# A change to a kernel

A Trainium2 kernel in raw Bass. Each change is traced through the code before it is run; then its result is given, and at the end why.

## The inputs

From the reference program:

~~~python
kernel_name = 'mk_seq_preln_d2_jaxref_r8_110f9f'
~~~

The reference program's inputs, by name, type and shape:

~~~text
L0_attn_hidden_states: float32 [2, 512, 512]
L0_attn_wq: float32 [4096, 512]
L0_attn_wk: float32 [1024, 512]
L0_attn_wv: float32 [1024, 512]
L0_attn_wo: float32 [512, 4096]
L0_ffn_gate_t: int32 [1792, 512]
L0_ffn_up_t: int32 [1792, 512]
L0_ffn_down_t: int32 [512, 1792]
L0_ffn_gate_s: float32 [1792]
L0_ffn_up_s: float32 [1792]
L0_ffn_down_s: float32 [512]
L1_attn_w_qkv: float32 [1536, 512]
L1_attn_b_qkv: float32 [1536]
L1_attn_w_out: float32 [512, 512]
L1_attn_b_out: float32 [512]
L1_ffn_A: float32 [64, 16, 512]
L1_ffn_B: float32 [64, 512, 16]
L1_ffn_Wr: float32 [64, 512]
~~~

## The kernel

This version passes the check below. Parts that the changes do not touch are left out, as marked.

~~~python
from contextlib import ExitStack
import numpy as np
import concourse.bass as bass
from concourse import mybir
P = 128
F32 = mybir.dt.float32
F32R = mybir.dt.float32r
I32 = mybir.dt.int32
ALU = mybir.AluOpType
ACT = mybir.ActivationFunctionType
BATCH, SEQ, D = 2, 512, 512
TOK = BATCH * SEQ
NT = TOK // P
DC = D // P
QT = SEQ // P
HEADS0, KV0, HD0 = 32, 8, 128
PER_KV = HEADS0 // KV0
# ... lines 18 to 22 left out
EPS = 1e-5
# ... lines 24 to 27 left out
class Model:
    def __init__(self, dram, x, ident, xT_hi, xT_lo, ident_in, ln_loaded, ln_semaphores, stats, moments):
        self.dram, self.x, self.ident = dram, x, ident
        self.xT_hi, self.xT_lo = xT_hi, xT_lo
        self.ident_in, self.ln_loaded, self.ln_semaphores = ident_in, ln_loaded, ln_semaphores
        self.stats, self.moments = stats, moments
def wait(engine, semaphore, value):
    if isinstance(value, int) and value <= 0:
        return
    engine.wait_ge(semaphore, value)
# ... lines 38 to 41 left out
LN_SEMAPHORES = ("stats_done", "moments_done", "var_done", "root_done", "inverse_done", "normal_done",
                 "turned_done", "hi_done", "lo_done")
def take_moments(nc, dve, m, number, t):
    stats_done, moments_done = m.ln_semaphores[:2]
    nc.vector.bn_stats(m.stats[:, t, :], m.x[:, t, :]).then_inc(stats_done, 1)
    dve.wait_ge(stats_done, number * NT + t + 1)
    nc.vector.bn_aggr(m.moments[:, t, :], m.stats[:, t, :]).then_inc(moments_done, 1)
class LayerNorm:
    def __init__(self, nc, m, ctx, number, normal, turned, load=None):
        self.nc, self.m, self.load, self.normal, self.turned = nc, m, load, normal, turned
        self.before, self.tiles_before = number, number * NT
# ... lines 53 to 116 stand in the diff
ROTATIONS = [x for x in PROJECTIONS if x[1] != "values"]
OUTPUTS = [x for s in range(GROUP) for x in
           ([(s, "out", 0), (s, "out", 1)] if SIDE[s] == "out" else []) + [(s, "attend", 0)]]
def attention0_phase(nc, m):
    dram = m.dram
    with ExitStack() as ctx:
        def sb(what, shape, dt=F32):
            return ctx.enter_context(nc.sbuf_tensor(f"a0_{what}", shape, dt))
        def pair(what, shape):
            return sb(f"{what}_hi", shape, F32R), sb(f"{what}_lo", shape, F32R)
        def sem(what):
            return ctx.enter_context(nc.semaphore(f"a0_{what}"))
        raw = sb("raw", [P, SLOTS, 512])
        zeros = sb("zeros", [P, 512])
        wq = pair("wq", [P, PER_KV, DC, HD0])
        wk = pair("wk", [P, DC, HD0])
        wv = pair("wv", [P, DC, HD0])
        wo = pair("wo", [P, PER_KV, D])
        keys = pair("keys", [P, BATCH, SEQ])
        values_turned = sb("values_turned", [P, SEQ])
        values = pair("values", [P, BATCH, QT, HD0])
        query = pair("query", [P, 4, SEQ])
# ... lines 139 to 146 left out
        total = sb("total", [P, 2, QT])
        inverse = sb("inverse", [P, 2, QT])
        probsT = pair("probsT", [P, 2, SEQ])
        attended = pair("attended", [P, BATCH, PER_KV, SEQ])
        ps_proj = ctx.enter_context(nc.psum_tensor("a0_ps_proj", [P, 2, 512], F32))
# ... lines 152 to 157 left out
        query_made, keys_made, values_made = sem("query_made"), sem("keys_made"), sem("values_made")
        rotation_scaled, rotation_added = sem("rotation_scaled"), sem("rotation_added")
        rotation_hi, rotation_split = sem("rotation_hi"), sem("rotation_split")
        values_copied, values_placed = sem("values_copied"), sem("values_placed")
        values_hi, values_split = sem("values_hi"), sem("values_split")
        score_made, first_scaled, score_masked = sem("score_made"), sem("first_scaled"), sem("score_masked")
        exp_done, total_inverted, probs_ready = sem("exp_done"), sem("total_inverted"), sem("probs_ready")
        turned, turned_hi, turned_split = sem("turned"), sem("turned_hi"), sem("turned_split")
        attend_made, attended_hi, attended_split = sem("attend_made"), sem("attended_hi"), sem("attended_split")
# ... lines 167 to 175 left out
        def values_count(g, s):
            return 2 * g + (2 if s == 1 else 3)
# ... lines 178 to 196 left out
        def projection_bank(g, s, what):
            return PROJECTIONS.index((s, what)) % 2
        def wait_projection_bank(pe, g, s, what):
            at = PROJECTIONS.index((s, what)) - 2
            gb = g if at >= 0 else g - 1
            sb_, before = PROJECTIONS[at]
# ... lines 203 to 206 left out
            else:
                wait(pe, rotation_scaled, rotation(gb, sb_, before))
        def wait_output_bank(pe, g, s, what, half):
            at = OUTPUTS.index((s, what, half)) - 2
            gb = g
            while True:
                if at < 0:
                    at, gb = at + len(OUTPUTS), gb - 1
                sb_, before, hb = OUTPUTS[at]
                if isinstance(gb, int) and gb < 0:
                    return
                if present(gb, sb_, before):
                    break
                at -= 2
            if before == "out":
                wait(pe, out_added, out_count(gb, sb_, hb))
            else:
                wait(pe, attended_split, GROUP * gb + sb_ + 1)
        norm = LayerNorm(nc, m, ctx, 0, [probs[:, k // 2, k % 2 * D:(k % 2 + 1) * D] for k in range(4)],
                         [ps[:, k, :] for ps in (ps_turn, ps_score) for k in range(2)], load=dram["x"])
# ... lines 227 to 239 stand in the diff
                wait(sp, piece_split, c - SLOTS + 1)
                fetch(c, what, which, 0)
            def group(g, last):
                for c, (what, which, _) in enumerate(PIECES):
                    if last and what != "wo":
                        continue
                    number = len(FIRST_PIECES) + c
                    done = len([x for x in PIECES[:c] if x[0] == "wo"]) if last else c
                    if last:
                        wait(sp, piece_split, len(FIRST_PIECES) + len(PIECES) * g + done)
                    else:
                        wait(sp, piece_split, len(PIECES) * g + number - SLOTS + 1)
# ... lines 252 to 256 left out
        def _(pool):
# ... lines 258 to 260 left out
            def split(number, count, landed, what, which):
                slot = number % SLOTS
                hi, lo = targets[what]
                if what in ("wq", "wo"):
                    hi, lo = hi[:, which], lo[:, which]
                if what == "wo":
                    src = raw[:, slot, :]
                else:
                    src = raw[:, slot, :].rearrange("p (c n) -> p c n", c=DC)
                    if what in ("wk", "wv"):
                        hi, lo = hi[:], lo[:]
                pool.wait_ge(raw_in[slot], 16 * landed)
                zero = zeros[:] if what == "wo" else zeros[:].rearrange("p (c n) -> p c n", c=DC)
                nc.gpsimd.tensor_tensor(hi, src, zero, ALU.add).then_inc(piece_hi, 1)
                pool.wait_ge(piece_hi, count + 1)
                nc.gpsimd.tensor_tensor(lo, src, hi.bitcast(F32), ALU.subtract).then_inc(piece_split, 1)
# ... lines 277 to 306 left out
            def group(g, last):
                for s in range(GROUP):
# ... lines 309 to 312 left out
                    for c, (what, which, step) in enumerate(PIECES):
# ... lines 314 to 317 left out
                        before = (2 if slot == 0 else 1) + len([x for x in range(c) if (len(FIRST_PIECES) + x) % SLOTS == slot])
                        if last:
                            done = len([x for x in PIECES[:c] if x[0] == "wo"])
                            before = (2 if slot == 0 else 1) + len(
# ... lines 322 to 325 left out
                        split(number, len(FIRST_PIECES) + len(PIECES) * g + done, 2 * g + before + 1, what, which)
                    if SIDE[s] == "keys" and present(g, s, "keys"):
                        split_rotated(g, s, "keys")
                    if present(g, s, "query"):
                        add_rotation(rotation(g, s, "query"))
            group(0, False)
            with pool.Fori(1, KV0 - 1) as g:
                group(g, False)
# ... lines 334 to 340 stand in the diff
                u = (s + 3) % GROUP
                b, j = u // PER_KV, u % PER_KV
                bank = projection_bank(g, s, "query")
                gq = g if s + 3 < GROUP else g + 1
                if chunks[0] == 0:
                    wait_projection_bank(pe, g, s, "query")
                    wait(pe, piece_split, weights_ready("wq", j, gq))
                for c in chunks:
                    last = product(nc, ps_proj[:, bank, :], (wq[0][:, j, c, :], wq[1][:, j, c, :]),
                                   (xT(m.xT_hi, c, b * SEQ, SEQ), xT(m.xT_lo, c, b * SEQ, SEQ)), c == 0, c == DC - 1)
                if chunks[-1] == DC - 1:
                    last.then_inc(query_made, 1)
# ... lines 353 to 360 left out
            def make_keys(g, s):
                b = 1 if s < 4 else 0
                bank = projection_bank(g, s, "keys")
                wait_projection_bank(pe, g, s, "keys")
                wait(pe, piece_split, weights_ready("wk", 0, g if b else g + 1))
                for c in range(DC):
                    last = product(nc, ps_proj[:, bank, :], (wk[0][:, c, :], wk[1][:, c, :]),
                                   (xT(m.xT_hi, c, b * SEQ, SEQ), xT(m.xT_lo, c, b * SEQ, SEQ)), c == 0, c == DC - 1)
                last.then_inc(keys_made, 1)
            def make_values(g, s):
                b = 1 if s < 4 else 0
                bank = projection_bank(g, s, "values")
                wait_projection_bank(pe, g, s, "values")
                wait(pe, piece_split, weights_ready("wv", 0, g if b else g + 1))
                for c in range(DC):
                    last = product(nc, ps_proj[:, bank, :], (wv[0][:, c, :], wv[1][:, c, :]),
                                   (xT(m.xT_hi, c, b * SEQ, SEQ), xT(m.xT_lo, c, b * SEQ, SEQ)), c == 0, c == DC - 1)
                last.then_inc(values_made, 1)
            def place_values(g, s):
                wait(pe, values_copied, values_count(g, s))
                for t in range(QT):
                    last = nc.tensor.transpose(ps_proj[:, projection_bank(g, s, "values"), t * P:(t + 1) * P],
                                               values_turned[:, t * P:(t + 1) * P], m.ident[:])
                last.then_inc(values_placed, 1)
            def score(g, s, i):
                u = (s + 1) % GROUP
                gu = g if s + 1 < GROUP else g + 1
                n = GROUP * gu + u
                b = u // PER_KV
                if i == 0:
                    wait(pe, rotation_split, query_rotation(gu, u))
                    if u == 0:
                        wait(pe, rotation_split, rotation(gu - 1, 4, "keys"))
                    elif u == PER_KV:
                        wait(pe, rotation_split, rotation(gu, 0, "keys"))
                wait(pe, score_masked, 4 * n + i - 1)
                q = (query[0][:, u % 4, i * P:(i + 1) * P], query[1][:, u % 4, i * P:(i + 1) * P])
                k = (keys[0][:, b, 0:P * (i + 1)], keys[1][:, b, 0:P * (i + 1)])
                product(nc, ps_score[:, i % 2, 0:P * (i + 1)], q, k, True, True).then_inc(score_made, 1)
# ... lines 400 to 434 left out
            def step(g, s):
# ... lines 436 to 455 left out
                if SIDE[s] == "values" and present(g, s, "values"):
                    place_values(g, s)
# ... lines 458 to 461 left out
                    turn(n, s, 3)
                if present(g, s, "query"):
                    make_query(g, s, [2, 3])
# ... lines 465 to 472 stand in the diff
                for s in range(GROUP):
                    step(g, s)
            for s in range(GROUP):
                step(KV0 - 1, s)
            for s in range(4):
                step(KV0, s)
# ... lines 479 to 485 stand in the diff
                slot = (s + 1) % 2
                at, w = SCORE_AT[i], P * (i + 1)
                dve.wait_ge(score_made, 4 * n + i + 1)
                if i > 0:
                    dve.sem_inc(wait_passed, 1)
                src = ps_score[:, i % 2, 0:w]
                if i == 0:
                    wait(dve, turned, 4 * (n - 1))
                    nc.vector.tensor_tensor(first_tile[:], src, unscale[:], ALU.mult).then_inc(first_scaled, 1)
                    dve.wait_ge(first_scaled, n + 1)
                    dve.sem_inc(wait_passed, 1)
                    src = first_tile[:]
                nc.vector.tensor_tensor_reduce(
                    out=probs[:, slot, at:at + w], in0=src, in1=causal[:, SEQ - w:SEQ], scale=-float(HD0) ** -0.5,
                    scalar=-LOWEST, op0=ALU.add, op1=ALU.min, accum_out=least[:, slot, i:i + 1]).then_inc(score_masked, 1)
            def split_turned(g, s, t):
# ... lines 502 to 504 left out
                nc.vector.tensor_tensor(probsT[1][:, t % 2, 0:w], ps_turn[:, t % 2, 0:w],
                                        probsT[0][:, t % 2, 0:w].bitcast(F32), ALU.subtract).then_inc(turned_split, 1)
            def rotate(g, s, what):
                bank = projection_bank(g, s, what)
                src = ps_proj[:, bank, :]
                cos, sin = (cos_q, sin_q) if what == "query" else (cos_k, sin_k)
                if what == "query":
                    dve.wait_ge(query_made, GROUP * g + s + 4)
                else:
                    dve.wait_ge(keys_made, 2 * g + (2 if s == 0 else 3))
                wait(dve, rotation_added, rotation(g, s, what) - 1)
# ... lines 516 to 521 stand in the diff
                    mask(g, s, 0)
                    mask(g, s, 1)
                if present(g, s, "attend"):
# ... lines 525 to 528 left out
                if side == "out":
                    b = 1 if s < 4 else 0
                    for h in range(2):
                        t = b * QT + 2 * (s % 2) + h
                        count = out_count(g, s, h)
                        dve.wait_ge(out_made, count)
                        wait(dve, out_added, count - QT)
                        nc.vector.tensor_tensor(m.x[:, t, :], ps_out[:, OUTPUTS.index((s, "out", h)) % 2, :],
                                                m.x[:, t, :], ALU.add).then_inc(out_added, 1)
                        if last_steps:
                            dve.wait_ge(out_added, count)
                            take_moments(nc, dve, m, 1, t)
                elif last_steps and s == 0:
                    dve.wait_ge(out_added, out_count(KV0 - 1, 7, 1))
                    for t in range(QT):
                        take_moments(nc, dve, m, 1, t)
                if present(g, s, "score"):
                    mask(g, s, 2)
                    mask(g, s, 3)
                if side == "keys":
                    rotate(g, s, "keys")
# ... lines 550 to 564 stand in the diff
                    b, j = s // PER_KV, s % PER_KV
# ... lines 566 to 573 stand in the diff
                for s in range(GROUP):
                    step(g, s)
            for s in range(GROUP):
                step(KV0 - 1, s)
            for s in range(4):
# ... lines 579 to 585 stand in the diff
                tile = probs[:, slot, SCORE_AT[i]:SCORE_AT[i + 1]]
                act.wait_ge(score_masked, 4 * n + i + 1)
                nc.scalar.activation(tile, tile, ACT.Exp, bias=least[:, slot, i:i + 1], scale=-1.0,
                                     accum_out=total[:, slot, i:i + 1]).then_inc(exp_done, 1)
            def round_turned(g, s, t):
                n = GROUP * g + s
                w = SEQ - t * P
                act.wait_ge(turned, 4 * n + t + 1)
                wait(act, attend_made, 4 * n + t - 1)
                nc.scalar.copy(probsT[0][:, t % 2, 0:w], ps_turn[:, t % 2, 0:w]).then_inc(turned_hi, 1)
            def round_rotated(g, s, what):
                act.wait_ge(rotation_added, rotation(g, s, what))
                if what == "query":
                    hi = query[0][:, (s + 3) % 4, :]
                    wait(act, score_made, 4 * (GROUP * g + s + 3 - 4) + 4)
                else:
                    b = 1 if s < 4 else 0
# ... lines 603 to 608 stand in the diff
                    exponent(g, s, 0)
                    exponent(g, s, 1)
                if present(g, s, "attend"):
                    round_turned(g, s, 0)
# ... lines 613 to 620 stand in the diff
                    exponent(g, s, 2)
                    exponent(g, s, 3)
                if present(g, s, "attend"):
# ... lines 624 to 634 stand in the diff
                    slot = (s + 1) % 2
                    act.wait_ge(total_inverted, n + 2)
                    for i in range(QT):
                        tile = probs[:, slot, SCORE_AT[i]:SCORE_AT[i + 1]]
                        nc.scalar.activation(tile, tile, ACT.Copy, scale=inverse[:, slot, i:i + 1]).then_inc(probs_ready, 1)
                if present(g, s, "attend"):
                    b, j = s // PER_KV, s % PER_KV
                    act.wait_ge(attend_made, 4 * n + 4)
# ... lines 643 to 650 stand in the diff
                for s in range(GROUP):
                    step(g, s)
            for s in range(GROUP):
                step(KV0 - 1, s)
def ffn0_phase(nc, m):
    dram = m.dram
    with ExitStack() as ctx:
        def sb(what, shape, dt=F32):
            return ctx.enter_context(nc.sbuf_tensor(f"f0_{what}", shape, dt))
        def pair(what, shape):
            return sb(f"{what}_hi", shape, F32R), sb(f"{what}_lo", shape, F32R)
        def sem(what):
            return ctx.enter_context(nc.semaphore(f"f0_{what}"))
# ... lines 664 to 684 left out
        norm = LayerNorm(nc, m, ctx, 1, [x[:, k, :] for x in (hidden, silu) for k in range(2)],
# ... lines 686 to 688 left out
        def _(sp):
# ... lines 690 to 692 left out
            def fetch(f, k):
                wait(sp, weights_split, 3 * f - 3)
                for w, name in enumerate(("gate", "up", "down")):
                    sp.dma_start(raw[:, k, w, :], dram[name][f]).then_inc(raw_in[k][w], 16)
# ... lines 697 to 701 left out
        def split_hi(act, f, k, use):
            for w, hi in enumerate((gate[0][:, k], up[0][:, k], down[0][:, f, :])):
# ... lines 704 to 709 left out
                nc.scalar.copy(hi, src).then_inc(weights_hi, 1)
        def split_lo(dve, f, k):
            for w, (hi, lo) in enumerate(((gate[0][:, k], gate[1][:, k]), (up[0][:, k], up[1][:, k]),
                                          (down[0][:, f, :], down[1][:, f, :]))):
                src = raw[:, k, w, :]
                if w < 2:
                    src = src.rearrange("p (c n) -> p c n", c=DC)
                dve.wait_ge(weights_hi, 3 * f + w + 1)
# ... lines 718 to 724 stand in the diff
                    split_hi(act, f + 1, 1 - k, use + k)
                for b in range(BATCH):
                    q = 2 * f + b
# ... lines 728 to 738 left out
                    nc.scalar.copy(hi, hidden[:, b, :]).then_inc(hidden_hi, 1)
# ... lines 740 to 747 left out
        def _(dve):
# ... lines 749 to 787 left out
        def _(pe):
# ... lines 789 to 799 left out
            def add_to_sums(f, k, first=False, last=False):
                pe.wait_ge(hidden_split, 2 * f + 1)
                for t in range(QT):
                    at = slice(t * P, (t + 1) * P)
                    mm = product(nc, ps_out[:, t, :], (hidden0[0][:, k, at], hidden0[1][:, k, at]),
                                 (down[0][:, f, :], down[1][:, f, :]), first, last)
                    if last:
# ... lines 807 to 813 stand in the diff
            add_to_sums(0, 0, first=True)
            make(1, 1, 1)
            with pe.Fori(1, FC // 2) as i:
# ... lines 817 to 829 left out
HPC = P // HD1
# ... lines 831 to 838 left out
def attention1_phase(nc, m):
    dram = m.dram
    with ExitStack() as ctx:
        def sb(what, shape, dt=F32):
            return ctx.enter_context(nc.sbuf_tensor(f"a1_{what}", shape, dt))
        def pair(what, shape):
            return sb(f"{what}_hi", shape, F32R), sb(f"{what}_lo", shape, F32R)
        def sem(what):
            return ctx.enter_context(nc.semaphore(f"a1_{what}"))
        raw = sb("raw", [P, 4, 512])
        zeros = sb("zeros", [P, 512])
        wq, wk, wv = pair("wq", [P, DC, P]), pair("wk", [P, DC, P]), pair("wv", [P, DC, P])
# ... lines 851 to 855 left out
        query, keys = pair("query", [P, SEQ]), pair("keys", [P, SEQ])
        stacked_q = sb("stacked_q", [P, BATCH, PAIRS, 2, SEQ], F32R)
        stacked_k = sb("stacked_k", [P, BATCH, PAIRS, SEQ], F32R)
        values_turned = sb("values_turned", [P, SEQ])
        values = sb("values", [P, BATCH, QT, HPC, 2, HD1], F32R)
# ... lines 861 to 863 left out
        total = sb("total", [P, 2, QT, 4])
        inverse = sb("inverse", [P, QT, 4])
# ... lines 866 to 875 left out
        raw_in = [sem(f"{w}_in") for w in ("wq", "wk", "wv", "wo")]
# ... lines 877 to 882 left out
        operand_hi, operand_split, values_hi = sem("operand_hi"), sem("operand_split"), sem("values_hi")
        score_made, score_masked, exp_done = sem("score_made"), sem("score_masked"), sem("exp_done")
        turned, turned_hi, turned_split, attend_made = sem("turned"), sem("turned_hi"), sem("turned_split"), sem("attend_made")
        total_inverted, attend_summed, result_made = sem("total_inverted"), sem("attend_summed"), sem("result_made")
# ... lines 887 to 939 left out
        norm = LayerNorm(nc, m, ctx, 2, [probs[:, k, 0:D] for k in range(4)],
# ... lines 941 to 943 left out
        def _(sp):
# ... lines 945 to 961 left out
            def load(c, what, of):
# ... lines 963 to 983 left out
        def _(pool):
# ... lines 985 to 1005 left out
            def split(landed, count, what):
                w = ("wq", "wk", "wv", "wo").index(what)
                pair_ = (wq, wk, wv, wo)[w]
                src, zero = raw[:, w, :], zeros[:]
                if what != "wo":
                    src, zero = (x.rearrange("p (c n) -> p c n", c=DC) for x in (src, zero))
                pool.wait_ge(raw_in[w], 16 * landed)
                nc.gpsimd.tensor_tensor(pair_[0][:], src, zero, ALU.add).then_inc(piece_hi, 1)
                pool.wait_ge(piece_hi, count)
                nc.gpsimd.tensor_tensor(pair_[1][:], src, pair_[0][:].bitcast(F32), ALU.subtract).then_inc(piece_split, 1)
# ... lines 1016 to 1037 left out
            pool.wait_ge(m.ln_semaphores[LN_SEMAPHORES.index("normal_done")], 3 * NT)
# ... lines 1039 to 1045 left out
        def _(pe):
# ... lines 1047 to 1068 left out
            def score(cu, u, i):
                n, b, j = STEPS1 * cu + u, u // HPC, u % HPC
                if i == 0 and j == 0:
                    wait(pe, stacked_q_in, 16 * DMAS_Q * (2 * cu + b + 1))
                    wait(pe, stacked_k_in, 16 * DMAS_K * (2 * cu + b + 1))
                wait(pe, score_masked, 4 * n + i - 1)
                nc.tensor.matmul(ps_score[:, i % 2, 0:P * (i + 1)], stacked_q[:, b, j // 2, j % 2, i * P:(i + 1) * P],
                                 stacked_k[:, b, j // 2, 0:P * (i + 1)], start=True, stop=True).then_inc(score_made, 1)
# ... lines 1077 to 1087 left out
            def attend(cu, u, part):
# ... lines 1089 to 1099 left out
                if part == 1:
                    last.then_inc(attend_made, 1)
            def turn_gathered(cu, u):
# ... lines 1103 to 1108 left out
                for t in range(QT):
                    last = nc.tensor.transpose(ps_back[:, t], gathered[:, t * P:(t + 1) * P], m.ident[:])
                last.then_inc(gathered_turned, 1)
            def turn_result(p):
                wait(pe, result_made, 2 * p + 2)
# ... lines 1114 to 1120 stand in the diff
                if turning:
                    turn(*turning, 0)
                    turn(*turning, 1)
                if scoring:
                    score(*scoring, 0)
                    score(*scoring, 1)
                if turning:
                    turn(*turning, 2)
                if attending:
                    attend(*attending, 0)
                if scoring:
                    score(*scoring, 2)
                    score(*scoring, 3)
                if attending:
                    attend(*attending, 1)
                if s % 4 == 0 and unit(*earlier(c, s, 1)[:2], 0):
                    turn_gathered(*earlier(c, s, 1)[:2])
                if result_period(c, s) is not None:
                    turn_result(result_period(c, s))
                if side(c, s):
                    side_work(c, s)
            each_chunk(pe, step)
        @block.vector
        def _(dve):
            norm.vector(dve)
            dve.wait_ge(consts_in, 16 * 3)
            def add_bias(c, s):
                what = side(c, s)
                of = c + 1 if what == "query" or s >= 8 else c
                add = bias[:, 0 if what == "query" else 1, bass.ds(of, 1)]
# ... lines 1151 to 1160 left out
            def mask(cu, u, i):
                n = STEPS1 * cu + u
                at, w = SCORE_AT[i], P * (i + 1)
                if i == 0:
                    wait(dve, turned, 3 * (n - 3))
                dve.wait_ge(score_made, 4 * n + i + 1)
                dve.sem_inc(wait_passed, 1)
                nc.vector.tensor_tensor_reduce(
                    out=probs[:, u % 4, at:at + w], in0=ps_score[:, i % 2, 0:w], in1=causal[:, SEQ - w:SEQ],
                    scale=-float(HD1) ** -0.5, scalar=-LOWEST, op0=ALU.add, op1=ALU.min,
                    accum_out=least[:, u % 4, i:i + 1]).then_inc(score_masked, 1)
# ... lines 1172 to 1176 left out
            def divide(cu, u):
                half, count = u // 4 % 2, 4 * cu + u // 4 + 1
# ... lines 1179 to 1187 left out
            def step(c, s):
# ... lines 1189 to 1224 left out
                if side1 == "spread":
                    b = batch_of(s1)
                    dve.wait_ge(values_hi, period(c1, s1) + 1)
                    heads = values[:, b].rearrange("p t j h d -> p (t j) h d")
                    nc.vector.tensor_tensor(heads[:, :, 1, :], ps_side[:].rearrange("p (n d) -> p n d", d=HD1),
                                            heads[:, :, 0, :].bitcast(F32), ALU.subtract).then_inc(side_read, 1)
                if result_period(c1, s1) is not None:
# ... lines 1232 to 1234 left out
                    nc.vector.scalar_tensor_tensor(attended[1][:], ps_back[:].rearrange("p t n -> p (t n)"), value_bias[:],
                                                   attended[0][:].bitcast(F32), ALU.add, ALU.subtract).then_inc(attended_split, 1)
                if scoring:
                    mask(*scoring, 2)
                    mask(*scoring, 3)
                if turning:
                    split_turned(*turning, 2)
# ... lines 1242 to 1248 stand in the diff
                tile = probs[:, u % 4, SCORE_AT[i]:SCORE_AT[i + 1]]
                if i == 0 and u % 4 == 0:
                    wait(act, total_inverted, 4 * cu + u // 4 - 1)
                act.wait_ge(score_masked, 4 * n + i + 1)
                nc.scalar.activation(tile, tile, ACT.Exp, bias=least[:, u % 4, i:i + 1], scale=-1.0,
                                     accum_out=total[:, u // 4 % 2, i, u % 4:u % 4 + 1]).then_inc(exp_done, 1)
            def round_turned(cu, u, t):
                n = STEPS1 * cu + u
                at = slice(TURNED_AT[t], TURNED_AT[t] + TURNED_WIDTH[t])
                if t == 0:
                    wait(act, attend_made, n - 1)
                act.wait_ge(turned, 3 * n + t + 1)
                nc.scalar.copy(probsT[0][:, u % 2, at], ps_turn[:, t, 0:TURNED_WIDTH[t]]).then_inc(turned_hi, 1)
            def gather(cu, u):
# ... lines 1263 to 1265 left out
                act.wait_ge(attend_made, STEPS1 * cu + u + 1)
                nc.scalar.copy(gathered[rows], ps_attend[0:2 * HD1]).then_inc(attend_read, 1)
# ... lines 1268 to 1273 left out
            def step(c, s):
# ... lines 1275 to 1302 left out
def moe_phase(nc, m, out):
    dram = m.dram
    with ExitStack() as ctx:
        def sb(what, shape, dt=F32):
            return ctx.enter_context(nc.sbuf_tensor(f"moe_{what}", shape, dt))
        def pair(what, shape):
            return sb(f"{what}_hi", shape, F32R), sb(f"{what}_lo", shape, F32R)
        def sem(what):
            return ctx.enter_context(nc.semaphore(f"moe_{what}"))
# ... lines 1312 to 1325 left out
        total, inverse = sb("total", [P, 2]), sb("inverse", [P, 2])
# ... lines 1327 to 1337 left out
        picked, exp_done, gates_made = sem("picked"), sem("exp_done"), sem("gates_made")
        ranks_gated, turned_hi, turned_split, added, stored = sem("ranks_gated"), sem("turned_hi"), sem("turned_split"), sem("added"), sem("stored")
        up_hi, up_split, zeros_set = sem("up_hi"), sem("up_split"), sem("zeros_set")
        norm = LayerNorm(nc, m, ctx, 3, [ranks[:, k // 2, k % 2 * D:(k % 2 + 1) * D] for k in range(4)],
# ... lines 1342 to 1346 left out
        def _(pool):
# ... lines 1348 to 1356 left out
        def _(sp):
# ... lines 1358 to 1367 left out
        def _(pe):
# ... lines 1369 to 1401 left out
            def make_out(t):
                if t >= 1:
                    pe.wait_ge(added, t)
                for k in range(KC):
                    if k % 4 == 0:
                        pe.wait_ge(turned_split, 2 * t + k // 4 + 1)
                        if t == 0:
# ... lines 1409 to 1415 stand in the diff
            for t in range(NT):
                turn(t)
                if t + 1 < NT:
# ... lines 1419 to 1421 left out
        def _(dve):
            def split_lo(i):
                src, (hi, lo), at, _ = pieces[i]
                dve.wait_ge(weights_hi, i + 1)
                nc.vector.tensor_tensor(lo[:, at], src, hi[:, at].bitcast(F32), ALU.subtract).then_inc(weights_split, 1)
# ... lines 1427 to 1466 left out
            for t in range(NT):
                if t + 1 < NT:
                    pick(t + 1)
                for half in range(2):
                    dve.wait_ge(turned_hi, 2 * t + half + 1)
                    nc.vector.tensor_tensor(ranksT[1][:, t % 2, 4 * half:4 * half + 4, :],
                                            ps_turn[:, half, :].rearrange("p (k n) -> p k n", k=4),
                                            ranksT[0][:, t % 2, 4 * half:4 * half + 4, :].bitcast(F32),
                                            ALU.subtract).then_inc(turned_split, 1)
# ... lines 1476 to 1478 left out
                nc.vector.tensor_tensor(m.x[:, t, :], ps_out[:], m.x[:, t, :], ALU.add).then_inc(added, 1)
        @block.scalar
        def _(act):
            def split_hi(i):
                src, (hi, _), at, landed = pieces[i]
                act.wait_ge(landed, 16)
                nc.scalar.copy(hi[:, at], src).then_inc(weights_hi, 1)
            def exponent(t):
                act.wait_ge(picked, 5 * t + 3)
# ... lines 1488 to 1494 stand in the diff
                act.wait_ge(scoresT_made, half + 1)
                nc.scalar.copy(scoresT[:, half * 512:(half + 1) * 512], ps_rank[0:EXPERTS, 1, half, :]).then_inc(scoresT_copied, 1)
            for i in range(3, 5):
                split_hi(i)
            exponent(0)
            for t in range(NT):
                if t + 1 < NT:
# ... lines 1502 to 1508 left out
def program(nc, dram, out):
    with ExitStack() as ctx:
        def sb(what, shape, dt=F32):
            return ctx.enter_context(nc.sbuf_tensor(what, shape, dt))
        m = Model(dram=dram, x=sb("x", [P, NT, D]), ident=sb("ident", [P, P]),
                  xT_hi=sb("xT_hi", [P, DC, TOK], F32R), xT_lo=sb("xT_lo", [P, DC, TOK], F32R),
                  ident_in=ctx.enter_context(nc.semaphore("ident_in")),
                  ln_loaded=[ctx.enter_context(nc.semaphore(f"ln_loaded{t}")) for t in range(NT)],
                  ln_semaphores=[ctx.enter_context(nc.semaphore(f"ln_{what}")) for what in LN_SEMAPHORES],
# ... lines 1518 to 1572 left out
def kernel(**inputs):
# ... lines 1574 to 1576 left out
    arrays, dram = {}, {}
    for name, a in {**lay_out(inputs), **shape_constants()}.items():
        arrays[f"in_{name}"] = np.ascontiguousarray(a)
        dram[name] = nc.dram_tensor(f"in_{name}", a.shape, mybir.dt.from_np(a.dtype), kind="ExternalInput").ap()
# ... lines 1581 to 1584 left out
~~~

## The check

Each version is built for the chip and then run in the instruction-level simulator with its race detector on. The run must end, and the outputs must be finite and agree with the reference within bounds. A version can fail by a data race, a semaphore race, a deadlock, NaN or inf, wrong values, a read of memory that it has not written, or a refusal by the build. The simulator fills memory that was never written with NaN and refuses most reads of bytes that still belong to an earlier tile. The race detector takes semaphore waits and drains, with what follows from them, as order. Queue order serves between TensorE's matmuls and transposes, except in the row-tile case below; on another engine it does not order a compute instruction's write after an earlier compute instruction's read, whatever the distance. It also counts as data races, when nothing orders them, two engines on one PSUM bank and 32-partition quadrant, reads included; two matmuls from different row tiles of one tiling mode into one bank and quadrant; and two Pool instructions in which different Q7 cores both read or both write the same 16 partitions, the cores being counted from each operand's start partition. A wait on an engine's compute instruction covers its earlier compute instructions. Most reads of SBUF or PSUM bytes last written under another tensor's name are refused, padding included.

## Change 1, to the kernel above

~~~diff
--- before.py
+++ after.py
@@ -53,64 +53,70 @@
         self.moments = m.moments
         self.shifted, self.deviation, self.inverse = (
             ctx.enter_context(nc.sbuf_tensor(f"ln{number}_{what}", [P, NT], F32)) for what in ("shifted", "deviation", "inverse"))
-    def sync(self, sp):
-        m = self.m
-        for t in range(NT):
-            sp.dma_start(m.x[:, t, :], self.load[t * P:(t + 1) * P, :]).then_inc(m.ln_loaded[t], 16)
-        sp.dma_start(m.ident[:], m.dram["ident"]).then_inc(m.ident_in, 16)
-    def vector(self, dve):
-        nc, m, before, tiles_before = self.nc, self.m, self.before, self.tiles_before
-        _, moments_done, var_done, root_done, inverse_done, normal_done, turned_done, hi_done, lo_done = m.ln_semaphores
+    def fetch(self, queue, t):
+        queue.dma_start(self.m.x[:, t, :], self.load[t * P:(t + 1) * P, :]).then_inc(self.m.ln_loaded[t], 16)
+    def normalise(self, dve, half):
+        nc, m, tiles_before, tiles = self.nc, self.m, self.tiles_before, slice(half * QT, (half + 1) * QT)
+        _, moments_done, var_done, root_done, inverse_done, normal_done, turned_done, _, _ = m.ln_semaphores
+        count = 2 * self.before + half + 1
         if self.load is not None:
-            for t in range(NT):
+            for t in range(half * QT, (half + 1) * QT):
                 dve.wait_ge(m.ln_loaded[t], 16)
                 take_moments(nc, dve, m, 0, t)
-        dve.wait_ge(moments_done, tiles_before + NT)
-        nc.vector.tensor_scalar(self.shifted[:], self.moments[:, :, 1], EPS, None, ALU.add).then_inc(var_done, 1)
-        dve.wait_ge(root_done, before + 1)
-        nc.vector.reciprocal(self.inverse[:], self.deviation[:]).then_inc(inverse_done, 1)
-        dve.wait_ge(inverse_done, before + 1)
-        def normalise(t):
-            if t >= 4:
+        dve.wait_ge(moments_done, tiles_before + (half + 1) * QT)
+        nc.vector.tensor_scalar(self.shifted[:, tiles], self.moments[:, tiles, 1], EPS, None, ALU.add).then_inc(var_done, 1)
+        dve.wait_ge(root_done, count)
+        nc.vector.reciprocal(self.inverse[:, tiles], self.deviation[:, tiles]).then_inc(inverse_done, 1)
+        dve.wait_ge(inverse_done, count)
+        for t in range(half * QT, (half + 1) * QT):
+            if half:
                 dve.wait_ge(turned_done, tiles_before + t - 3)
             nc.vector.tensor_scalar(self.normal[t % 4], m.x[:, t, :], self.moments[:, t, 0:1], self.inverse[:, t:t + 1],
                                     ALU.subtract, ALU.mult).then_inc(normal_done, 1)
-        for t in range(3):
-            normalise(t)
-        for t in range(NT):
+    def split(self, dve, half):
+        nc, m, tiles_before = self.nc, self.m, self.tiles_before
+        _, _, _, _, _, _, turned_done, hi_done, lo_done = m.ln_semaphores
+        for t in range(half * QT, (half + 1) * QT):
             dve.wait_ge(hi_done, tiles_before + t + 1)
             nc.vector.tensor_tensor(m.xT_lo[:, :, t * P:(t + 1) * P], self.turned[t % 4].rearrange("p (c n) -> p c n", c=DC),
                                     m.xT_hi[:, :, t * P:(t + 1) * P].bitcast(F32), ALU.subtract).then_inc(lo_done, 1)
-            if t + 3 < NT:
-                normalise(t + 3)
-        dve.wait_ge(turned_done, tiles_before + NT)
-    def scalar(self, act):
-        nc, m, before, tiles_before = self.nc, self.m, self.before, self.tiles_before
-        _, _, var_done, root_done, _, _, turned_done, hi_done, _ = m.ln_semaphores
-        act.wait_ge(var_done, before + 1)
-        nc.scalar.activation(self.deviation[:], self.shifted[:], ACT.Sqrt).then_inc(root_done, 1)
-        for t in range(NT):
+        dve.wait_ge(turned_done, tiles_before + (half + 1) * QT)
+    def vector(self, dve):
+        for half in range(2):
+            self.normalise(dve, half)
+            self.split(dve, half)
+    def root(self, act, half):
+        nc, m, before = self.nc, self.m, self.before
+        _, _, var_done, root_done, _, _, _, _, _ = m.ln_semaphores
+        tiles = slice(half * QT, (half + 1) * QT)
+        act.wait_ge(var_done, 2 * before + half + 1)
+        nc.scalar.activation(self.deviation[:, tiles], self.shifted[:, tiles], ACT.Sqrt).then_inc(root_done, 1)
+    def round(self, act, half):
+        nc, m, tiles_before = self.nc, self.m, self.tiles_before
+        _, _, _, _, _, _, turned_done, hi_done, _ = m.ln_semaphores
+        for t in range(half * QT, (half + 1) * QT):
             act.wait_ge(turned_done, tiles_before + t + 1)
             nc.scalar.copy(m.xT_hi[:, :, t * P:(t + 1) * P], self.turned[t % 4].rearrange("p (c n) -> p c n", c=DC)).then_inc(hi_done, 1)
-    def tensor(self, pe):
+    def tensor(self, pe, half):
         nc, m, tiles_before = self.nc, self.m, self.tiles_before
         _, _, _, _, _, normal_done, turned_done, _, lo_done = m.ln_semaphores
-        if self.load is not None:
+        if self.load is not None and half == 0:
             pe.wait_ge(m.ident_in, 16)
-        for t in range(NT):
+        for t in range(half * QT, (half + 1) * QT):
             pe.wait_ge(normal_done, tiles_before + t + 1)
-            if t >= 4:
+            if half:
                 pe.wait_ge(lo_done, tiles_before + t - 3)
             for c in range(DC):
                 last = nc.tensor.transpose(self.turned[t % 4][:, c * P:(c + 1) * P], self.normal[t % 4][:, c * P:(c + 1) * P], m.ident[:])
             last.then_inc(turned_done, 1)
-        pe.wait_ge(lo_done, tiles_before + NT)
+    def ready(self, pe, half):
+        pe.wait_ge(self.m.ln_semaphores[-1], self.tiles_before + (half + 1) * QT)
 GROUP = 2 * PER_KV
 UNITS = KV0 * GROUP
 SIDE = {0: "keys", 1: "values", 2: "out", 3: "out", 4: "keys", 5: "values", 6: "out", 7: "out"}
 PIECES = [("wk", 0, 1), ("wq", 0, 2), ("wv", 0, 2), ("wq", 1, 3), ("wo", 0, 4), ("wo", 1, 4), ("wo", 2, 5),
           ("wo", 3, 5), ("wq", 2, 6), ("wq", 3, 7)]
-FIRST_PIECES = [("wk", 0), ("wv", 0), ("wq", 0), ("wq", 1), ("wq", 2), ("wq", 3)]
+FIRST_PIECES = [("wk", 0), ("wq", 0), ("wv", 0), ("wq", 1), ("wq", 2), ("wq", 3)]
 SLOTS = 5
 PROJECTIONS = [(s, what) for s in range(GROUP) for what in
                ([SIDE[s]] if SIDE[s] != "out" else []) + ["query"]]
@@ -227,13 +233,16 @@
         block = ctx.enter_context(nc.Block())
         @block.sync
         def _(sp):
-            norm.sync(sp)
+            for t in range(QT):
+                norm.fetch(sp, t)
             def fetch(number, what, which, g):
                 slot = number % SLOTS
                 src = dram[what][g, which] if what in ("wq", "wo") else dram[what][g]
                 sp.dma_start(raw[:, slot, :], src).then_inc(raw_in[slot], 16)
             for c, (what, which) in enumerate(FIRST_PIECES):
-                if c == SLOTS:
+                if c == 1:
+                    sp.dma_start(m.ident[:], dram["ident"]).then_inc(m.ident_in, 16)
+                if c == 3:
                     for table, name in ((cos_q, "cos_q"), (sin_q, "sin_q"), (cos_k, "cos_k"), (sin_k, "sin_k"),
                                         (causal, "causal"), (unscale, "unscale")):
                         sp.dma_start(table[:], dram[name]).then_inc(consts_in, 16)
@@ -334,7 +343,8 @@
             group(KV0 - 1, True)
         @block.tensor
         def _(pe):
-            norm.tensor(pe)
+            norm.tensor(pe, 0)
+            norm.ready(pe, 0)
             def xT(part, c, at, size):
                 return part[:, c, at:at + size]
             def make_query(g, s, chunks):
@@ -465,8 +475,18 @@
                 if present(g, s, "attend"):
                     attend(g, s, 2)
                     attend(g, s, 3)
-            for s in (4, 5, 6, 7):
-                step(-1, s)
+            make_keys(-1, 4)
+            make_query(-1, 5, [0, 1, 2, 3])
+            make_values(-1, 5)
+            norm.tensor(pe, 1)
+            place_values(-1, 5)
+            make_query(-1, 6, [0, 1, 2, 3])
+            norm.ready(pe, 1)
+            score(-1, 7, 0)
+            score(-1, 7, 1)
+            make_query(-1, 7, [0, 1, 2, 3])
+            score(-1, 7, 2)
+            score(-1, 7, 3)
             for s in range(GROUP):
                 step(0, s)
             with pe.Fori(1, KV0 - 1) as g:
@@ -479,7 +499,9 @@
         @block.vector
         def _(dve):
             half = P // 2
-            norm.vector(dve)
+            norm.normalise(dve, 0)
+            norm.split(dve, 0)
+            norm.normalise(dve, 1)
             dve.wait_ge(consts_in, 16 * 6)
             def mask(g, s, i):
                 n = GROUP * g + s + 1
@@ -516,6 +538,14 @@
                 nc.vector.tensor_tensor(by_cos[:], src, cos[:], ALU.mult)
                 nc.vector.tensor_tensor(by_sin[0:half], src[half:P], sin[half:P], ALU.mult)
                 nc.vector.tensor_tensor(by_sin[half:P], src[0:half], sin[0:half], ALU.mult).then_inc(rotation_scaled, 1)
+            def split_values(g, s):
+                b = 1 if s < 4 else 0
+                dve.wait_ge(values_hi, values_count(g, s))
+                nc.vector.tensor_tensor(values[1][:, b], ps_proj[:, projection_bank(g, s, "values"), :].rearrange(
+                    "p (t d) -> p t d", t=QT), values[0][:, b].bitcast(F32), ALU.subtract).then_inc(values_split, 1)
+            def invert(g, s):
+                dve.wait_ge(exp_done, 4 * (GROUP * g + s + 1) + 4)
+                nc.vector.reciprocal(inverse[:, (s + 1) % 2, :], total[:, (s + 1) % 2, :]).then_inc(total_inverted, 1)
             def step(g, s):
                 n = GROUP * g + s
                 if present(g, s, "score"):
@@ -550,15 +580,11 @@
                 if present(g, s, "attend"):
                     split_turned(g, s, 2)
                 if present(g, s, "score"):
-                    dve.wait_ge(exp_done, 4 * (n + 1) + 4)
-                    nc.vector.reciprocal(inverse[:, (s + 1) % 2, :], total[:, (s + 1) % 2, :]).then_inc(total_inverted, 1)
+                    invert(g, s)
                 if present(g, s, "attend"):
                     split_turned(g, s, 3)
                 if side == "values":
-                    b = 1 if s < 4 else 0
-                    dve.wait_ge(values_hi, values_count(g, s))
-                    nc.vector.tensor_tensor(values[1][:, b], ps_proj[:, projection_bank(g, s, "values"), :].rearrange(
-                        "p (t d) -> p t d", t=QT), values[0][:, b].bitcast(F32), ALU.subtract).then_inc(values_split, 1)
+                    split_values(g, s)
                 if present(g, s, "query"):
                     rotate(g, s, "query")
                 if present(g, s, "attend"):
@@ -566,8 +592,17 @@
                     dve.wait_ge(attended_hi, n + 1)
                     nc.vector.tensor_tensor(attended[1][:, b, j, :], ps_out[:, OUTPUTS.index((s, "attend", 0)) % 2, :],
                                             attended[0][:, b, j, :].bitcast(F32), ALU.subtract).then_inc(attended_split, 1)
-            for s in (4, 5, 6, 7):
-                step(-1, s)
+            rotate(-1, 4, "keys")
+            rotate(-1, 5, "query")
+            norm.split(dve, 1)
+            split_values(-1, 5)
+            rotate(-1, 6, "query")
+            mask(-1, 7, 0)
+            mask(-1, 7, 1)
+            rotate(-1, 7, "query")
+            mask(-1, 7, 2)
+            mask(-1, 7, 3)
+            invert(-1, 7)
             for s in range(GROUP):
                 step(0, s)
             with dve.Fori(1, KV0 - 1) as g:
@@ -579,7 +614,13 @@
                 step(KV0, s)
         @block.scalar
         def _(act):
-            norm.scalar(act)
+            norm.fetch(act, 4)
+            norm.fetch(act, 5)
+            norm.fetch(act, 6)
+            norm.fetch(act, 7)
+            norm.root(act, 0)
+            norm.round(act, 0)
+            norm.root(act, 1)
             def exponent(g, s, i):
                 n = GROUP * g + s + 1
                 slot = (s + 1) % 2
@@ -603,6 +644,15 @@
                     hi = keys[0][:, b, :]
                     wait(act, score_made, 4 * GROUP * g if b else 4 * (GROUP * g + PER_KV))
                 nc.scalar.copy(hi, rotated[:]).then_inc(rotation_hi, 1)
+            def turn_values(g, s):
+                act.wait_ge(values_made, values_count(g, s))
+                nc.scalar.copy(values_turned[:], ps_proj[:, projection_bank(g, s, "values"), :]).then_inc(values_copied, 1)
+            def round_values(g, s):
+                b = 1 if s < 4 else 0
+                act.wait_ge(values_placed, values_count(g, s))
+                wait(act, attend_made, 4 * GROUP * g if b else 4 * (GROUP * g + PER_KV))
+                nc.scalar.copy(values[0][:, b], ps_proj[:, projection_bank(g, s, "values"), :].rearrange(
+                    "p (t d) -> p t d", t=QT)).then_inc(values_hi, 1)
             def step(g, s):
                 n = GROUP * g + s
                 if present(g, s, "score"):
@@ -613,8 +663,7 @@
                     round_turned(g, s, 1)
                 side = SIDE[s] if present(g, s, SIDE[s]) else None
                 if side == "values":
-                    act.wait_ge(values_made, values_count(g, s))
-                    nc.scalar.copy(values_turned[:], ps_proj[:, projection_bank(g, s, "values"), :]).then_inc(values_copied, 1)
+                    turn_values(g, s)
                 if present(*step_before(g, s), "query"):
                     round_rotated(*step_before(g, s), "query")
                 if present(g, s, "score"):
@@ -624,11 +673,7 @@
                     round_turned(g, s, 2)
                     round_turned(g, s, 3)
                 if side == "values":
-                    b = 1 if s < 4 else 0
-                    act.wait_ge(values_placed, values_count(g, s))
-                    wait(act, attend_made, 4 * GROUP * g if b else 4 * (GROUP * g + PER_KV))
-                    nc.scalar.copy(values[0][:, b], ps_proj[:, projection_bank(g, s, "values"), :].rearrange(
-                        "p (t d) -> p t d", t=QT)).then_inc(values_hi, 1)
+                    round_values(g, s)
                 if side == "keys":
                     round_rotated(g, s, "keys")
                 if present(g, s, "score"):
@@ -643,8 +688,12 @@
                     wait(act, out_made, NT * g if b else NT * g - PER_KV)
                     nc.scalar.copy(attended[0][:, b, j, :],
                                    ps_out[:, OUTPUTS.index((s, "attend", 0)) % 2, :]).then_inc(attended_hi, 1)
-            for s in (4, 5, 6, 7):
-                step(-1, s)
+            round_rotated(-1, 4, "keys")
+            turn_values(-1, 5)
+            norm.round(act, 1)
+            round_rotated(-1, 5, "query")
+            round_values(-1, 5)
+            step(-1, 7)
             for s in range(GROUP):
                 step(0, s)
             with act.Fori(1, KV0 - 1) as g:
@@ -718,7 +767,9 @@
                 nc.vector.tensor_tensor(lo, src, hi.bitcast(F32), ALU.subtract).then_inc(weights_split, 1)
         @block.scalar
         def _(act):
-            norm.scalar(act)
+            for half in range(2):
+                norm.root(act, half)
+                norm.round(act, half)
             split_hi(act, 0, 0, 1)
             def chunk(f, k, use, last=False):
                 if not last:
@@ -807,7 +858,9 @@
                         mm.then_inc(out_done, 1)
                     elif t == QT - 1:
                         mm.then_inc(summed, 1)
-            norm.tensor(pe)
+            norm.tensor(pe, 0)
+            norm.tensor(pe, 1)
+            norm.ready(pe, 1)
             make(0, 0, 0)
             make(0, 0, 1)
             make(1, 1, 0)
@@ -1114,7 +1167,9 @@
                 for t in range(QT):
                     last = nc.tensor.transpose(ps_back[:, t], result[:, t].rearrange("p j d -> p (j d)"), m.ident[:])
                 last.then_inc(result_turned, 1)
-            norm.tensor(pe)
+            norm.tensor(pe, 0)
+            norm.tensor(pe, 1)
+            norm.ready(pe, 1)
             pe.wait_ge(pick_in, 16)
             def step(c, s):
                 scoring, turning, attending = unit(c, s, 3), unit(c, s, 1), unit(c, s, 0)
@@ -1242,7 +1297,9 @@
             each_chunk(dve, step)
         @block.scalar
         def _(act):
-            norm.scalar(act)
+            for half in range(2):
+                norm.root(act, half)
+                norm.round(act, half)
             act.wait_ge(consts_in, 16 * 3)
             def exponent(cu, u, i):
                 n = STEPS1 * cu + u
@@ -1409,7 +1466,9 @@
                             pe.wait_ge(up_split, k + 4)
                     last = product(nc, ps_out[:], [x[:, t % 2, k, :] for x in ranksT], [x[:, k, :] for x in up], k == 0, k == KC - 1)
                 last.then_inc(out_made, 1)
-            norm.tensor(pe)
+            norm.tensor(pe, 0)
+            norm.tensor(pe, 1)
+            norm.ready(pe, 1)
             make_scores()
             rank(0)
             turn_scores()
@@ -1488,7 +1547,9 @@
                 if t >= 2:
                     act.wait_ge(gates_made, 4 * (t - 1))
                 nc.scalar.activation(expd[:, t % 2, :], scores[:, t % 2, :], ACT.Exp, bias=lowest[:, t % 2:t % 2 + 1]).then_inc(exp_done, 1)
-            norm.scalar(act)
+            for half in range(2):
+                norm.root(act, half)
+                norm.round(act, half)
             for i in range(3):
                 split_hi(i)
             for half in range(2):
~~~

### Trace

1. Hunks in order.
- LayerNorm: `fetch` on one tile, and `normalise`, `split`, `root`, `round`, `tensor`, `ready`, each on 4 tiles; `var_done`, `root_done`, `inverse_done` now count two per norm.
- `FIRST_PIECES`: wk, wq0, wv, wq1, wq2, wq3.
- SP: x tiles 0-3, `ident` before piece 1, constants before piece 3.
- PE, DVE and ACT prologues of attention0: explicit lists replace `step(-1, 4..7)`; ACT also issues x tiles 4-7.
- DVE and ACT: helpers `split_values`, `invert`, `turn_values`, `round_values`.
- ffn0, attention1, moe: ACT and PE call the halves.

2. Norm counts. `count = 2 * self.before + half + 1` gives 1,2 for norm 0, 3,4 for norm 1, and 7,8 for norm 3. DVE increments `var_done` once per half and ACT waits for `2 * before + half + 1`; `root_done` and `inverse_done` match. The tile semaphores still rise by 8 per norm, so attention1's Pool wait on `normal_done` at `3 * NT` keeps its meaning.

3. Can half 0 of a later norm read moments not yet made? It waits for `tiles_before + 4`, against 8 before. That count proves tiles 0-3 only if tiles come in ascending order. `take_moments` itself waits `number * NT + t + 1` on `stats_done` just after tile t's increment; a first tile t=4 would wait for 5 with 1 made. Attention0 takes t 0..3 at `s == 0`, then 4..7 at s 2 and 3. Ascending order closes this.

4. Buffer reuse in the norm. Tile 4 writes `normal[0]` after `turned_done` 1 and `turned[0]` after `lo_done` 1; tile 7 waits for 4 on both. ACT reads `turned[t % 4]`, then DVE reads it behind `hi_done`, so two engines are never in one of those banks together. The slices of `shifted`, `deviation` and `inverse` are disjoint between halves. In ffn0, attention1 and moe the order root, round, root, round faces DVE's normalise, split, normalise, split: ACT's second `root` needs `var_done` from DVE's second normalise, which follows split 0's waits for `hi_done` and `turned_done` of half 0 and raises `var_done` after its wait on `moments_done`, ahead of its wait on `root_done`. No cycle.

5. Loads. Each x tile has its own `ln_loaded[t]`, so DMAs from SP and ACT need no mutual order; the Trainium skill says completion is not FIFO per issuing engine, and DVE waits on each semaphore in full. `ident_in` is waited for in half 0. DVE waits `consts_in` at 96 before its first `rotate` and mask. The last first piece uses slot 0 and SP waits `c - SLOTS + 1` = 1 split, which is wk in both orders.

6. Does the new piece order break a weight wait? wv and wq0 exchange positions 2 and 3. `weights_ready` and Pool's first-piece loop are left out, so whether they index the list cannot be read. Printed Pool code counts by `len(FIRST_PIECES)`, still 6, and slot 0 still landed twice. Nothing printed shows a stale number.

7. Data for the early projections. After `ready(pe, 0)` the columns 0-511 of xT are split. `make_keys(-1, 4)` has b = 0; `make_query` at s = 5, 6 has u = 0, 1, so b = 0; `make_values(-1, 5)` has b = 0. All read columns 0-511, while `round` and `split` of half 1 write 512-1023. The next b = 1 use, `make_keys(0, 0)`, follows `ready(pe, 1)`.

8. Projection banks, from PROJECTIONS indices: keys4 is 6, bank 0; query4 is 7 and not present; values5 is 8, bank 0; query5 is 9, bank 1; query6 is 10, bank 0; query7 is 11, bank 1.
- query5 uses bank 1 first; its predecessor is the absent query4. The wait's treatment of that entry is partly unprinted, but its arguments match the former call.
- values5 waits on keys4's `rotation_scaled`.
- query6's predecessor is values5; that branch is unprinted, but the helper there must cover `values_split`, and bank 0 is read in the chain `values_copied`, `values_placed`, `values_hi`, `values_split`.
- query7 waits on query5's rotation scaled.
So moving query5 in front of values5 shares no bank.

9. Question: a deadlock across the new lists? Run them.
- DVE does normalise 0, split 0, normalise 1. The last needs root 1, which ACT reaches after `round(0)`. Good.
- PE: keys4, so DVE rotates; Pool adds; ACT rounds keys; `rotation_added` lets DVE rotate query5 (`query_made` 8*-1+5+4 = 1).
- PE: values5 with `values_count(-1, 5)` = 1; ACT `turn_values`.
- PE: `tensor(pe, 1)` needs `normal_done` 5-8 and `lo_done` 1-4, both already issued upstream. ACT `round(1)`, then DVE `split(1)`.
- PE `place_values` needs `values_copied` 1, given before ACT's `round(1)`. ACT rounds query5 (DVE's scaling precedes its `split(1)`), then `round_values`; DVE `split_values`; PE query6; DVE rotates 6 at `query_made` 2.
- PE `ready(pe, 1)` needs `lo_done` 8, issued before `split_values`.
- Scores 0 and 1 need `rotation_split` of query5 and keys4, both rounded by ACT earlier. DVE masks 0 and 1; PE query7; DVE rotates 7 with `query_made` 3; scores 2 and 3 need `score_masked` 1 and 2. ACT's `step(-1, 7)` exponentiates 0 and 1, rounds query6, exponentiates 2 and 3, then waits `total_inverted` 1, which `invert(-1, 7)` gives after `exp_done` 4.
Pool's prologue is left out, but the rotation order keys4, query5, query6, query7 is the former one.

10. Could rotate 7 before masks 2 and 3 stall? It waits for query6's addition, which needs rotate 6 and a freed `rotated` from query5, rounded by ACT before `round_values`. Closed.

11. Scratch under the norm. `normal` lies in `probs` slots 0 and 1; `mask(-1, 7, 0)` writes slot 0 after `split(dve, 1)` waited `turned_done` 8, so PE has finished reading. `turned` lies in `ps_turn` and `ps_score`; score 0 writes `ps_score` after `lo_done` 8, covering DVE's reads and, through `hi_done`, ACT's. `mask(-1, 7, 0)` computes n = 0, slot 0, and `first_scaled` 1, as the former step did.

12. Names. In DVE's attention0 block `half` stays 64, since `norm` receives literals. In the ACT blocks of ffn0, attention1 and moe the loop over `half` around `norm.root` and `norm.round` is new; the printed uses there set their own. New methods do not collide with attributes. Operands are narrower slices of former ones, legal on the same engines.

13. Weighing. No printed line gives a fault. The riskiest access is half 1's transposes into `ps_turn` and `ps_score` amid batch-0 projections, closed by `pe.wait_ge(lo_done, tiles_before + t - 3)` and `norm.ready(pe, 1)` before the first score. The remaining doubt is the unprinted Pool prologue and `weights_ready` under the new piece order. The forecast is a pass.

Verdict before the run: it passes the check (chance of passing: 83 in 100).

### Result

The version passed the check.

## Why change 1 passed

A near version deadlocked:

~~~text
DeadlockException: Deadlock detected!
simulate(): machine quiescent with 23 timeline(s) still parked — deadlock:
  core 0 I-182: parked on SemWait { wait: SyncWait { sync_type: semaphore, id: 131, ant_name: Some("a0_rotation_scaled"), wait_mode: sem_ge_imm, wait_value: Some(1), wait_reg: None }, receive_overhead_ns: 35 }
  core 0 I-2858: parked on SemWait { wait: SyncWait { sync_type: semaphore, id: 112, ant_name: Some("ln_root_done"), wait_mode: sem_ge_imm, wait_value: Some(2), wait_reg: None }, receive_overhead_ns: 7 }
[cut]
~~~

From that version to this one (the hunks that bear on the fault; 6 others are left out):

~~~diff
--- before.py
+++ after.py
@@ -86,10 +86,13 @@
             self.normalise(dve, half)
             self.split(dve, half)
-    def scalar(self, act, half):
-        nc, m, before, tiles_before = self.nc, self.m, self.before, self.tiles_before
-        _, _, var_done, root_done, _, _, turned_done, hi_done, _ = m.ln_semaphores
+    def root(self, act, half):
+        nc, m, before = self.nc, self.m, self.before
+        _, _, var_done, root_done, _, _, _, _, _ = m.ln_semaphores
         tiles = slice(half * QT, (half + 1) * QT)
         act.wait_ge(var_done, 2 * before + half + 1)
         nc.scalar.activation(self.deviation[:, tiles], self.shifted[:, tiles], ACT.Sqrt).then_inc(root_done, 1)
+    def round(self, act, half):
+        nc, m, tiles_before = self.nc, self.m, self.tiles_before
+        _, _, _, _, _, _, turned_done, hi_done, _ = m.ln_semaphores
         for t in range(half * QT, (half + 1) * QT):
             act.wait_ge(turned_done, tiles_before + t + 1)
@@ -616,5 +619,7 @@
             norm.fetch(act, 6)
             norm.fetch(act, 7)
-            norm.scalar(act, 0)
+            norm.root(act, 0)
+            norm.round(act, 0)
+            norm.root(act, 1)
             def exponent(g, s, i):
                 n = GROUP * g + s + 1
@@ -681,7 +690,9 @@
                                    ps_out[:, OUTPUTS.index((s, "attend", 0)) % 2, :]).then_inc(attended_hi, 1)
             round_rotated(-1, 4, "keys")
-            norm.scalar(act, 1)
-            for s in (5, 6, 7):
-                step(-1, s)
+            turn_values(-1, 5)
+            norm.round(act, 1)
+            round_rotated(-1, 5, "query")
+            round_values(-1, 5)
+            step(-1, 7)
             for s in range(GROUP):
                 step(0, s)
~~~

The place most easily broken is the ACT queue between the two norm halves. DVE runs `norm.normalise(dve, 1)` before `rotate(-1, 4, "keys")`, and that call stops at `dve.wait_ge(root_done, count)` with count 2.

Only ACT's second `root` raises `root_done` to 2. It needs `var_done` 2, which DVE has already issued.

Here ACT runs `norm.root(act, 1)` straight after `norm.round(act, 0)`, so DVE moves on to the key rotation that `round_rotated(-1, 4, "keys")` later needs.

The near version called `norm.scalar(act, 0)`, then `round_rotated(-1, 4, "keys")`, and only then `norm.scalar(act, 1)`, which held the second square root. ACT therefore waited on `rotation_added`, and that waits on the `rotate` which DVE had not reached.

The message shows I-2858 parked on `ln_root_done` at 2, which is DVE's wait. I-182, parked on `a0_rotation_scaled` at 1, is likely Pool's add or PE's bank wait, both behind that rotation. ACT's own parked wait is cut from the message.

The rule comes from the code: each queue runs in order, so an increment placed behind a wait that depends on it never comes. No skill page is needed. A chip run of either version: not run.

The trace in hindsight. The forecast was right. Step 9 decided it: normalise 1 "needs root 1, which ACT reaches after `round(0)`"; here it comes straight after, ahead of `round_rotated(-1, 4, "keys")`, which is the order the near version lacked. Step 13 ranks the half 1 transposes as the riskiest access and does not return to this wait, although step 9 had closed it.



Step 6 (`weights_ready`, Pool's first-piece loop), step 8 (the branch for a values predecessor, and query4 being absent) and step 9 (Pool's prologue) rested on left-out lines. Step 3 shows ascending tiles in print only for norm 1. The pass settles these doubts for the simulator.

To carry over. When a phase is split into halves interleaved with other work on several queues, list for each queue which increments stand behind each wait. A small producer such as one square root must stand before any wait that depends on its consumer's later work.
